# A change to a kernel

A Trainium2 kernel in raw Bass. Each change is traced through the code before it is run; then its result is given, and at the end why.

## The inputs

From the reference program:

~~~python
kernel_name = 'mk_metaformer_d1_conv_nhwc384_r4_dcdbd2'
~~~

The reference program's inputs, by name, type and shape:

~~~text
x: float32 [16, 56, 56, 96]
L0_conv_A: float32 [96, 96]
L0_conv_Bm: float32 [96, 96]
L0_conv_Cm: float32 [96, 96]
L0_conv_ln1_w: float32 [96]
L0_conv_ln1_b: float32 [96]
L0_conv_ln2_w: float32 [96]
L0_conv_ln2_b: float32 [96]
L0_conv_W1: float32 [96, 384]
L0_conv_b1: float32 [384]
L0_conv_W2: float32 [384, 96]
L0_conv_b2: float32 [96]
L0_ffn_gate_w: float32 [96, 4]
L0_ffn_gate_b: float32 [4]
L0_ffn_w1: float32 [4, 96, 384]
L0_ffn_b1: float32 [4, 384]
L0_ffn_w2: float32 [4, 384, 96]
L0_ffn_b2: float32 [4, 96]
~~~

## The kernel

This version passes the check below. Parts that the changes do not touch are left out, as marked.

~~~python
from contextlib import ExitStack
import concourse.bass as bass
from concourse import mybir
F32 = mybir.dt.float32
F32R = mybir.dt.float32r
I32 = mybir.dt.int32
U32 = mybir.dt.uint32
ALU = mybir.AluOpType
ACT = mybir.ActivationFunctionType
AX_X = mybir.AxisListType.X
P = 128
WIN = 7
TILES = WIN * WIN
SUBS = 8
C = 96
TOK = SUBS * P
BANK = 512
HALF_SUBS = SUBS // 2
HID = 384
KB = HID // P
EXPERTS = 4
N = TILES * TOK
EPS_C, EPS_1, EPS_T = 1e-6, 1e-5, 1e-5
COL_B, COL_W1, COL_E = 0, C, C + HID
WCOLS = COL_E + EXPERTS * HID
KR = C + 2
CG = C + EXPERTS
CGX = CG + EXPERTS
COL_X2, COL_BELOW, COL_T, COL_ID = 0, C, C + EXPERTS, 2 * C + EXPERTS
ROW = COL_ID + 1
PAIRS = ((0, 1), (0, 2), (0, 3), (1, 2), (1, 3), (2, 3))
TYPES = len(PAIRS)
BLK = BANK
BSUBS = BLK // P
BLOCKS = N // BLK + TYPES - 1
STRIDE = N + BLK
SPARE = TYPES * STRIDE
SPARE_BLOCKS = TYPES - 1
NOWHERE = float(1 << 20)
E_HI, E_LO, E_DHI, E_DLO, E_B2 = 0, HID, 2 * HID, 2 * HID + KB * C, 2 * HID + 2 * KB * C
EW = E_B2 + 1
EW_PITCH = EW + 1
X_RING = 5
# ... lines 44 to 46 left out
UNITS = 2 * KB
PART_RING = 5
UP_RING = 4
AHEAD = 3
IN_RING = 4
EW_RING = 4
OUT_RING = 3
POS_STEPS = 5
GATE_STEPS = 7
# ... lines 56 to 63 stand in the diff
    return 0 <= t < TILES
def periods():
    return range(-3, TILES + 2)
class Region:
    def __init__(self):
        self.freed = None
    def take(self, pe, sem, value):
        if self.freed is not None:
            pe.wait_ge(*self.freed)
        self.freed = (sem, value)
def build_program(nc, x, up_w, state_w, turned_w, mlp_down_w, down_w, gate_w, up_b, gate_b, down_b, ln_wb, out):
    ctx = ExitStack()
    def sb(name, shape, dt=F32):
        return ctx.enter_context(nc.sbuf_tensor(name, shape, dt))
    def ps(name, shape):
        return ctx.enter_context(nc.psum_tensor(name, shape, F32))
    def sem(name):
        return ctx.enter_context(nc.semaphore(name))
# ... lines 82 to 84 left out
    with ctx:
        turn_ps = ps("turn_ps", [P, TOK])
        mix_ps = ps("mix_ps", [P, TOK])
        up_ps = ps("up_ps", [P, 2, BANK])
        y_ps = ps("y_ps", [P, BANK])
        tok_ps = ps("tok_ps", [P, BANK])
        mix_tok = mix_ps[:, :].rearrange("p (b n) -> p b n", b=2)[:, :, 0:HALF_SUBS * CGX].rearrange(
            "p b (s c) -> p b s c", s=HALF_SUBS)
        tok_y = tok_ps[:, 0:HALF_SUBS * CG].rearrange("p (s c) -> p s c", s=HALF_SUBS)
        w_raw = sb("w_raw", [C, WCOLS])
        w_sc = sb("w_sc", [C, COL_E])
        b_aug = sb("b_aug", [C + 1, CG])
        turned = sb("turned", [C, C + HID])
        w_hi = sb("w_hi", [P, WCOLS - COL_W1], F32R)
        w_lo = sb("w_lo", [P, WCOLS - COL_W1], F32R)
        a_aug = sb("a_aug", [C, CG])
        c_aug = sb("c_aug", [CG, CGX])
        gate_raw = sb("gate_raw", [C, EXPERTS])
        gate_bias = sb("gate_bias", [P, EXPERTS])
        d_mlp = sb("d_mlp", [P, KB, CG])
        d_raw = sb("d_raw", [P, KB * EXPERTS, C])
        d_hi = sb("d_hi", [P, KB * EXPERTS, C], F32R)
# ... lines 107 to 112 stand in the diff
        neg_half = sb("neg_half", [P, 2, SUBS])
        euler = sb("euler", [P, BSUBS * EXPERTS])
        ids0 = sb("ids0", [P, SUBS])
        restart = sb("restart", [P, TYPES, SUBS])
        tau7 = sb("tau7", [P, TYPES + 1])
        steps512 = sb("steps512", [P, TYPES, N // BLK])
        part_no = sb("part_no", [P, 1])
        expert_cols = sb("expert_cols", [P, EXPERTS])
        vec = sb("vec", [P, 3, TYPES + 1])
        pad_rows = sb("pad_rows", [P, BSUBS, ROW])
        x_in = sb("x_in", [P, X_RING, SUBS, C])
        x_n = sb("x_n", [P, 2, SUBS, C])
        x_t = sb("x_t", [C + 1, TOK])
        h_t = sb("h_t", [CG, TOK])
        xr_n = sb("xr_n", [P, SUBS, C])
        x_xr = sb("x_xr", [P, 2, SUBS, CG])
        y_hi = sb("y_hi", [KR, TOK], F32R)
        y_lo = sb("y_lo", [C, TOK], F32R)
        g = sb("g", [P, G_RING, BANK])
        y_sb = sb("y_sb", [CG, 2, BANK])
# ... lines 133 to 135 left out
        var_eps = sb("var_eps", [P, 3, SUBS])
        rstd_r = sb("rstd_r", [P, 2, SUBS])
        rstd_xt = sb("rstd_xt", [P, 2, 2, SUBS])
# ... lines 139 to 142 left out
        score = sb("score", [P, SUBS, EXPERTS])
        top = sb("top", [P, SUBS])
        beaten = sb("beaten", [P, SUBS, EXPERTS, EXPERTS])
# ... lines 146 to 152 stand in the diff
        place_sum = sb("place_sum", [P, SUBS])
        pos = sb("pos", [P, ROW_RING, SUBS], U32)
        found = sb("found", [P, TYPES])
        over = sb("over", [P, TYPES, N // BLK])
        n_blk = sb("n_blk", [P, TYPES + 1])
        last_blk = sb("last_blk", [P, TYPES + 1])
        first_blk = sb("first_blk", [P, TYPES + 1])
        nth = sb("nth", [P, TYPES + 1])
        mine = sb("mine", [P, TYPES + 1])
        picked = sb("picked", [P, 3, TYPES + 1])
# ... lines 163 to 167 left out
        pad_at = sb("pad_at", [1, TYPES], I32)
        ew = sb("ew", [P, EW_RING, EW_PITCH], F32R)
        rows2 = sb("rows2", [P, IN_RING, BSUBS, ROW])
        g_hi = sb("g_hi", [P, PART_RING, BANK], F32R)
        g_lo = sb("g_lo", [P, PART_RING, BANK], F32R)
# ... lines 173 to 178 left out
        inv = sb("inv", [P, BSUBS])
        weight = sb("weight", [P, 2, BSUBS, 2])
        idx = sb("idx", [P, OUT_RING, BSUBS], U32)
# ... lines 182 to 192 stand in the diff
        up_done, down_done, y_turned = sem("up_done"), sem("down_done"), sem("y_turned")
        ranked = sem("ranked")
        x_n_ok, x_t_ok, h_t_ok, y_hi_ok = sem("x_n_ok"), sem("x_t_ok"), sem("h_t_ok"), sem("y_hi_ok")
        gelu_done, y_copied, t_n_ok = sem("gelu_done"), sem("y_copied"), sem("t_n_ok")
        stats_ok = [sem(f"stats_ok{k}") for k in range(3)]
        moment_ok = [sem(f"moment_ok{k}") for k in range(3)]
        dev_ok = sem("dev_ok")
        shift_x_ok, shift_r_ok, shift_t_ok = sem("shift_x_ok"), sem("shift_r_ok"), sem("shift_t_ok")
        xr_n_ok, in_gate_ok, x_xr_ok = sem("xr_n_ok"), sem("in_gate_ok"), sem("x_xr_ok")
        y_lo_ok, x2_ok = sem("y_lo_ok"), sem("x2_ok")
        gate_step, pos_step = sem("gate_step"), sem("pos_step")
        base_set, score_counted = sem("base_set"), sem("score_counted")
        var_ok = [sem(f"var_ok{k}") for k in range(3)]
        rstd_r_ok, rstd_xt_ok = sem("rstd_r_ok"), sem("rstd_xt_ok")
        id_ok = sem("id_ok")
        scattered = [sem(f"scattered{i}") for i in range(ROW_RING)]
        table_step, table_turned, table_ok, pairs_spread, pair_ok = (
            sem(n) for n in ("table_step", "table_turned", "table_ok", "pairs_spread", "pair_ok"))
        spare_set, padded = sem("spare_set"), sem("padded")
        ew_loaded = [sem(f"ew_loaded{i}") for i in range(EW_RING)]
        dw_loaded = [sem(f"dw_loaded{i}") for i in range(EW_RING)]
        rows_loaded = [sem(f"rows_loaded{i}") for i in range(IN_RING)]
        t_turned, t_hi_ok, t_lo_ok = sem("t_turned"), sem("t_hi_ok"), sem("t_lo_ok")
        up2_done, gelu2_done, hi_done, lo_done, down2_done = (
            sem(n) for n in ("up2_done", "gelu2_done", "hi_done", "lo_done", "down2_done"))
        y2_copied, y2_turned, ex_ok, weight_step, weight_ok, combined, idx_ok = (
            sem(n) for n in ("y2_copied", "y2_turned", "ex_ok", "weight_step", "weight_ok", "combined", "idx_ok"))
        stored = [sem(f"stored{i}") for i in range(OUT_RING)]
        block = ctx.enter_context(nc.Block())
        def f(ap):
            return ap.bitcast(F32)
        def half(h):
            return slice(h * BANK, (h + 1) * BANK)
        def sub(s):
            return slice(s * P, (s + 1) * P)
        def up_bank(n):
            return (turn_ps[:, half(0)], turn_ps[:, half(1)], up_ps[:, 0, :], up_ps[:, 1, :])[n % UP_RING]
        def y2_bank(q):
            return mix_ps[0:C, half(q % 2)]
        @block.sync
        def _(sp):
            def load_x(t):
                if t >= X_RING:
# ... lines 236 to 242 stand in the diff
                at = SPARE + i * BLK
# ... lines 244 to 251 stand in the diff
                                (E_DHI, f(d_hi[:, d, :]).rearrange("p k c -> p (k c)")),
# ... lines 253 to 259 stand in the diff
                at = sp.value_load(pad_at[0:1, k:k + 1], min_val=0, max_val=SPARE - BLK)
                sp.dma_start(sorted_rows[bass.ds(at, BLK), :].rearrange("(p s) c -> p (s c)", s=BSUBS),
                             pad_rows[:, :, :].rearrange("p s c -> p (s c)")).then_inc(padded, 16)
            sp.wait_ge(expert_saved, 16 * 5 * EXPERTS)
            sp.wait_ge(spare_set, 16 * SPARE_BLOCKS)
            sp.wait_ge(padded, 16 * TYPES)
            for i in range(ROW_RING):
                sp.wait_ge(scattered[i], 16 * SUBS * len(range(i, TILES, ROW_RING)))
            def load_rows(b):
                if b >= IN_RING:
                    sp.wait_ge(combined, 2 * (b - IN_RING) + 2)
                at = sp.value_load(table[0:1, b:b + 1], min_val=0, max_val=SPARE + (SPARE_BLOCKS - 1) * BLK)
                sp.dma_start(rows2[:, b % IN_RING, :, :].rearrange("p s c -> p (s c)"),
                             sorted_rows[bass.ds(at, BLK), :].rearrange("(p s) c -> p (s c)", s=BSUBS)).then_inc(
                                 rows_loaded[b % IN_RING], 16)
            def expert_at(q):
                b, i = q // 2, q % 2
                return sp.value_load(table[0:1, (1 + i) * P + b:(1 + i) * P + b + 1], min_val=0, max_val=(EXPERTS - 1) * P)
            def load_up(q):
                if q >= EW_RING:
                    sp.wait_ge(up2_done, KB * (q - EW_RING + 1))
                at = expert_at(q)
                sp.dma_start(f(ew[:, q % EW_RING, 0:E_DHI]), expert_w[bass.ds(at, P), 0:E_DHI]).then_inc(ew_loaded[q % EW_RING], 16)
            def load_down(q):
                if q >= EW_RING:
                    sp.wait_ge(y2_copied, q - EW_RING + 1)
                at = expert_at(q)
                sp.dma_start(f(ew[:, q % EW_RING, E_DHI:EW]), expert_w[bass.ds(at, P), E_DHI:EW]).then_inc(
# ... lines 288 to 301 left out
        def _(pool):
            pool.memset(ident[:, :], 0.0).then_inc(const_step, 1)
            pool.memset(ones[:, :], 1.0).then_inc(const_step, 1)
            pool.memset(neg_half[:, :, :], -0.5).then_inc(const_step, 1)
            pool.memset(euler[:, :], 2.718281828459045).then_inc(const_step, 1)
            pool.iota(ids0[:, :], pattern=[[1, SUBS]], base=0, channel_multiplier=SUBS,
                      allow_small_or_imprecise_dtypes=True).then_inc(const_step, 1)
            pool.memset(restart[:, :, :], 1.0).then_inc(const_step, 1)
            pool.iota(tau7[:, :], pattern=[[1, TYPES + 1]], base=0, channel_multiplier=0,
                      allow_small_or_imprecise_dtypes=True).then_inc(const_step, 1)
            pool.iota(steps512[:, :, :], pattern=[[0, TYPES], [BLK, N // BLK]], base=0, channel_multiplier=0,
                      allow_small_or_imprecise_dtypes=True).then_inc(const_step, 1)
            pool.iota(part_no[:, :], pattern=[[1, 1]], base=0, channel_multiplier=1,
                      allow_small_or_imprecise_dtypes=True).then_inc(const_step, 1)
            pool.iota(expert_cols[:, :], pattern=[[P, EXPERTS]], base=0, channel_multiplier=0,
                      allow_small_or_imprecise_dtypes=True).then_inc(const_step, 1)
            pool.memset(pad_rows[:, :, :], 0.0).then_inc(const_step, 1)
            pool.memset(vec[:, :, :], 0.0).then_inc(const_step, 1)
            pool.memset(beaten[:, :, :, :], 0.0).then_inc(const_step, 1)
            pool.wait_ge(const_step, 13)
            pool.affine_select(out=ident[:, :], in_=ident[:, :], compare_op=ALU.not_equal, fill=1.0,
                               base=0, pattern=[[-1, P]], channel_multiplier=1).then_inc(const_step, 1)
            pool.affine_select(out=earlier[:, :], in_=ones[:, :], compare_op=ALU.is_ge, fill=0.0,
                               base=-1, pattern=[[1, P]], channel_multiplier=-1).then_inc(const_step, 1)
            pool.memset(restart[:, :, 0:1], 0.0).then_inc(const_step, 1)
            pool.memset(pad_rows[:, :, COL_ID:ROW], NOWHERE).then_inc(const_step, 1)
            for k, (a, b) in enumerate(PAIRS):
                pool.memset(vec[:, 1, k:k + 1], float(P * a))
                ins = pool.memset(vec[:, 2, k:k + 1], float(P * b))
            ins.then_inc(const_step, 1)
            pool.memset(vec[:, 2, TYPES:TYPES + 1], float(P)).then_inc(const_step, 1)
            pool.tensor_scalar(tau7[:, :], tau7[:, :], float(STRIDE), 0.0, ALU.mult, ALU.add).then_inc(const_step, 1)
            pool.wait_ge(const_step, 20)
            pool.tensor_scalar(base[:, :], tau7[:, 0:TYPES], 1.0, -1.0, ALU.mult, ALU.add).then_inc(const_step, 1)
            pool.wait_ge(const_step, CONSTS)
            def rstd_of_r(t):
                pool.wait_ge(var_ok[LN_R], t + 1)
                if t >= 2:
# ... lines 340 to 345 stand in the diff
                    pool.wait_ge(var_ok[LN_T], t - 3)
                if 2 <= t < TILES + 2:
# ... lines 348 to 354 stand in the diff
                    pool.wait_ge(pos_step, POS_STEPS * (t + 1))
                    pool.wait_ge(t_n_ok, t + 1)
                    pool.tensor_scalar(rows[:, r, :, COL_ID], ids0[:, :], 1.0, float(t * TOK), ALU.mult, ALU.add).then_inc(id_ok, 1)
                    pool.wait_ge(id_ok, t + 1)
                for s in subs:
                    pool.indirect_dma_start(
# ... lines 361 to 372 stand in the diff
                    pool.wait_ge(weight_step, 6 * (b - 2) + 2)
                pool.tensor_tensor(ex[:, b % 2, :, :], euler[:, :].rearrange("p (s e) -> p s e", s=BSUBS),
                                   rows2[:, b % IN_RING, :, COL_BELOW:COL_T], ALU.pow).then_inc(ex_ok, 1)
# ... lines 376 to 388 left out
        @block.scalar
        def _(act):
            act.dma_start(w_raw[:, COL_B:COL_W1], up_w[:, COL_B:COL_W1]).then_inc(first_loaded, 16)
# ... lines 392 to 415 stand in the diff
                    act.wait_ge(shift_x_ok, t + 1)
                    if t >= 2:
                        act.wait_ge(x_turned, t - 1)
                for s in range(part * HALF_SUBS, (part + 1) * HALF_SUBS):
                    ins = act.activation(x_n[:, t % 2, s, :], x_in[:, t % X_RING, s, :], ACT.Identity,
                                         scale=rstd_xt[:, t % 2, 0, s:s + 1], bias=shift_x[:, t % 2, s:s + 1])
# ... lines 422 to 431 left out
            def normalise_rows(t):
                act.wait_ge(shift_t_ok, t + 1)
                for s in range(HALF_SUBS, SUBS):
                    ins = act.activation(rows[:, t % ROW_RING, s, COL_T:COL_ID], rows[:, t % ROW_RING, s, COL_X2:COL_BELOW], ACT.Identity,
                                         scale=rstd_xt[:, t % 2, 1, s:s + 1], bias=shift_t[:, s - HALF_SUBS:s - HALF_SUBS + 1])
                ins.then_inc(t_n_ok, 1)
            def gelu(t, u):
# ... lines 439 to 442 left out
                act.activation(g[:, n % G_RING, :], up_ps[:, n % 2, :], ACT.Gelu).then_inc(gelu_done, 1)
            def copy_y(t, h):
                m = 2 * t + h
                act.wait_ge(down_done, KB * (m + 1))
                if m >= 2:
                    act.wait_ge(y_turned, m - 1)
                if m == 0:
                    act.wait_ge(gate_sums, GATE_SUMS)
                act.activation(y_sb[:, m % 2, :], y_ps[0:CG, :], ACT.Identity, bias=b2_col[0:CG, 0:1]).then_inc(y_copied, 1)
            for p in periods():
                r = p + 1
                if tile(p):
# ... lines 455 to 457 left out
                    act.copy(y_hi[0:C, :], turn_ps[0:C, :]).then_inc(y_hi_ok, 1)
                if tile(p + 2):
                    normalise_x(p + 2, 0)
                if tile(r):
# ... lines 462 to 464 left out
                    act.copy(h_t[:, :], mix_ps[0:CG, :]).then_inc(h_t_ok, 1)
# ... lines 466 to 480 left out
                    gelu(p, 5)
                if tile(p + 2):
                    act.wait_ge(x_turned, p + 3)
# ... lines 484 to 494 stand in the diff
                    act.wait_ge(lo_done, n - G_RING + 1)
                act.activation(g[:, n % G_RING, :], up_bank(n), ACT.Gelu).then_inc(gelu2_done, 1)
            def part_hi(n):
# ... lines 498 to 501 left out
            def t_hi(b):
# ... lines 503 to 505 left out
                act.copy(y_hi[0:C, half(b % 2)], y_ps[0:C, :]).then_inc(t_hi_ok, 1)
            def copy_y2(q):
                act.wait_ge(down2_done, KB * (q + 1))
                if q >= 2:
                    act.wait_ge(y2_turned, q - 1)
                act.activation(y_sb[0:C, q % 2, :], y2_bank(q), ACT.Identity,
                               bias=f(ew[0:C, q % EW_RING, E_B2:E_B2 + 1])).then_inc(y2_copied, 1)
            t_hi(0)
            for n in range(AHEAD):
                gelu2(n)
                part_hi(n)
            for b in range(BLOCKS):
                for u in range(UNITS):
                    n = UNITS * b + u
                    if n + AHEAD < UNITS * BLOCKS:
                        gelu2(n + AHEAD)
                    if u % KB == KB - 1:
                        copy_y2(n // KB)
                    if n + AHEAD < UNITS * BLOCKS:
                        part_hi(n + AHEAD)
                    if u == 0 and b + 1 < BLOCKS:
                        t_hi(b + 1)
        @block.vector
        def _(dve):
            dve.memset(a_aug[:, C:CG], 0.0)
            dve.memset(c_aug[:, :], 0.0)
# ... lines 532 to 562 stand in the diff
                dve.tensor_copy(c_aug[0:C, C:CG], mix_ps[0:C, BANK:BANK + EXPERTS])
# ... lines 564 to 572 stand in the diff
                    ins = dve.bn_stats(stats[:, k, s, :], src(s))
                ins.then_inc(stats_ok[k], 1)
            def variance(k, t, used):
                dve.wait_ge(stats_ok[k], t + 1)
# ... lines 577 to 582 left out
                dve.tensor_scalar(var_eps[:, k, :], moment[:, k, :, 1], LN_SCALE[k], LN_EPS[k], ALU.mult, ALU.add).then_inc(
                    var_ok[k], 1)
            def take_xr(t):
# ... lines 586 to 588 left out
                dve.tensor_tensor(dst[:, :, :, C:CG], mix_tok[:, :, :, CG:CGX],
                                  dev_x[:, t % DEV_RING, :].rearrange("p (b s) -> p b s", b=2).unsqueeze(3).to_broadcast(
                                      [P, 2, HALF_SUBS, EXPERTS]), ALU.mult).then_inc(in_gate_ok, 1)
                dve.tensor_tensor(dst[:, :, :, 0:C], mix_tok[:, :, :, 0:C],
                                  x_in[:, t % X_RING, :, :].rearrange("p (b s) c -> p b s c", b=2), ALU.add)
                dve.wait_ge(in_gate_ok, t + 1)
                dve.tensor_tensor(dst[:, :, :, C:CG], mix_tok[:, :, :, C:CG], dst[:, :, :, C:CG], ALU.add).then_inc(x_xr_ok, 1)
# ... lines 596 to 601 left out
            def shift_of_x(t):
# ... lines 603 to 606 left out
                dve.tensor_tensor(dev_x[:, t % DEV_RING, :], var_eps[:, LN_X, :], rstd_xt[:, t % 2, 0, :], ALU.mult).then_inc(dev_ok, 1)
            def shift_of_rows(t):
                if t >= 1:
                    dve.wait_ge(t_n_ok, t)
                dve.scalar_tensor_tensor(shift_t[:, :], in0=moment[:, LN_T, HALF_SUBS:, 0], scalar=-1.0,
                                         in1=rstd_xt[:, t % 2, 1, HALF_SUBS:], op0=ALU.mult, op1=ALU.mult).then_inc(shift_t_ok, 1)
# ... lines 613 to 623 left out
            def gate(t):
# ... lines 625 to 627 left out
                dve.tensor_tensor(score[:, :, :], rows[:, r, :, COL_BELOW:COL_T],
                                  rstd_xt[:, t % 2, 1, :].unsqueeze(2).to_broadcast([P, SUBS, EXPERTS]), ALU.mult).then_inc(gate_step, 1)
# ... lines 630 to 642 left out
                dve.tensor_tensor(rows[:, r, :, COL_BELOW:COL_T], score[:, :, :],
                                  top[:, :].unsqueeze(2).to_broadcast([P, SUBS, EXPERTS]), ALU.subtract).then_inc(gate_step, 1)
# ... lines 645 to 650 left out
                for e in range(EXPERTS - 1):
                    n = EXPERTS - 1 - e
                    ins = dve.tensor_tensor(of_pair[:, k:k + n, :].rearrange("p k s -> p s k"), kept[:, :, e + 1:],
                                            kept[:, :, e:e + 1].to_broadcast([P, SUBS, n]), ALU.mult)
# ... lines 655 to 659 left out
                dve.tensor_tensor_scan(count[:, :, :].rearrange("p k s -> p (k s)"), restart[:, :, :].rearrange("p k s -> p (k s)"),
                                       of_pair[:, :, :].rearrange("p k s -> p (k s)"), 0.0, ALU.mult, ALU.add).then_inc(score_counted, 1)
            def positions(t):
                def after(n):
                    dve.wait_ge(pos_step, POS_STEPS * t + n)
                dve.wait_ge(ranked, t + 1)
                if t >= 1:
                    dve.wait_ge(base_set, t)
# ... lines 668 to 674 stand in the diff
                after(3)
                dve.tensor_reduce(place_sum[:, :], place[:, :, :].rearrange("p k s -> p s k"), AX_X, ALU.add).then_inc(pos_step, 1)
                after(4)
                dve.tensor_copy(pos[:, t % ROW_RING, :], place_sum[:, :]).then_inc(pos_step, 1)
            for p in periods():
                r = p + 1
                if tile(p):
                    dve.wait_ge(y_hi_ok, p + 1)
                    dve.tensor_tensor(y_lo[:, :], turn_ps[0:C, :], f(y_hi[0:C, :]), ALU.subtract).then_inc(y_lo_ok, 1)
                if tile(p - 1):
# ... lines 685 to 687 left out
                    variance(LN_T, p - 1, (rstd_xt_ok, p + 3))
                if tile(p + 3):
                    t = p + 3
                    dve.wait_ge(x_loaded[t % X_RING], 16 * (t // X_RING + 1))
# ... lines 692 to 701 stand in the diff
                    variance(LN_R, r, (rstd_r_ok, r))
                    take_xr(r)
                    shift_of_r(r)
                if tile(p - 2):
                    positions(p - 2)
                if tile(p):
                    add_x2(p, 0)
                if tile(p + 3) or tile(p - 1):
# ... lines 710 to 715 stand in the diff
                    normalise_rows(p - 1)
            def after(n):
                dve.wait_ge(table_step, n)
            def wide(ap, shape):
                return ap.to_broadcast(shape)
            dve.wait_ge(base_set, TILES)
            dve.wait_ge(const_step, CONSTS)
            dve.memset(n_blk[:, TYPES:], float(BLOCKS))
            dve.tensor_tensor(found[:, :], base[:, :], tau7[:, 0:TYPES], ALU.subtract).then_inc(table_step, 1)
            dve.tensor_scalar(pad_at[:, :], base[0:1, :], 1.0, None, ALU.add).then_inc(table_ok, 1)
            after(1)
            dve.scalar_tensor_tensor(over[:, :, :], in0=wide(found[:, :].unsqueeze(2), [P, TYPES, N // BLK]), scalar=1.0,
                                     in1=steps512[:, :, :], op0=ALU.add, op1=ALU.is_gt).then_inc(table_step, 1)
            after(2)
            dve.tensor_reduce(n_blk[:, 0:TYPES], over[:, :, :], AX_X, ALU.add).then_inc(table_step, 1)
            after(3)
            dve.tensor_tensor_scan(last_blk[:, :], ones[:, 0:TYPES + 1], n_blk[:, :], 0.0, ALU.mult, ALU.add).then_inc(table_step, 1)
            after(4)
            dve.tensor_tensor(first_blk[:, :], last_blk[:, :], n_blk[:, :], ALU.subtract).then_inc(table_step, 1)
# ... lines 735 to 750 left out
            dve.tensor_tensor(pair_1h[:, :, :], wide(expert_cols[:, :].unsqueeze(1), [P, 2, EXPERTS]),
                              wide(blk[:, 1:3].unsqueeze(2), [P, 2, EXPERTS]), ALU.is_equal).then_inc(table_step, 1)
# ... lines 753 to 756 left out
            def part_lo(n):
                dve.wait_ge(hi_done, n + 1)
                dve.tensor_tensor(g_lo[:, n % PART_RING, :], g[:, n % G_RING, :], f(g_hi[:, n % PART_RING, :]),
                                  ALU.subtract).then_inc(lo_done, 1)
            def t_lo(b):
                dve.wait_ge(t_hi_ok, b + 1)
                dve.tensor_tensor(y_lo[:, half(b % 2)], y_ps[0:C, :], f(y_hi[0:C, half(b % 2)]), ALU.subtract).then_inc(t_lo_ok, 1)
            def weights(b):
# ... lines 765 to 768 left out
                dve.tensor_tensor(both[:, :, :, :], wide(e.unsqueeze(2), [P, BSUBS, 2, EXPERTS]),
                                  wide(pair_of[:, b, :, :].unsqueeze(1), [P, BSUBS, 2, EXPERTS]), ALU.mult).then_inc(weight_step, 1)
# ... lines 771 to 781 left out
                dve.tensor_tensor(weight[:, b % 2, :, :], e_pair[:, :, :], wide(inv[:, :].unsqueeze(2), [P, BSUBS, 2]),
# ... lines 783 to 787 left out
            def combine(q):
# ... lines 789 to 795 left out
                dve.wait_ge(y2_turned, q + 1)
                for s in range(BSUBS):
                    ins = dve.scalar_tensor_tensor(dst[:, s, :], in0=tok_ps[:, s * C:(s + 1) * C],
# ... lines 799 to 812 stand in the diff
                    n = UNITS * b + u
                    if u == 1 and b >= 1:
                        combine(2 * b - 1)
# ... lines 816 to 820 left out
                    if n + AHEAD < UNITS * BLOCKS:
                        part_lo(n + AHEAD)
                    if u == 0 and b + 1 < BLOCKS:
                        t_lo(b + 1)
            combine(2 * BLOCKS - 1)
        @block.tensor
        def _(pe):
            turn, tok = Region(), Region()
            pe.wait_ge(first_loaded, 16 * FIRST_LOADS)
            pe.matmul(turn_ps[0:1, 0:C], ln_col[:, 1:2], w_raw[:, COL_B:COL_W1], start=True, stop=True)
            turn.take(pe, prep, 4)
# ... lines 832 to 847 stand in the diff
                return ins
            def up(t, u):
                n, h, k = UNITS * t + u, u // KB, u % KB
# ... lines 851 to 857 stand in the diff
                pe.matmul(up_ps[:, n % 2, :], w_hi[0:KR, c], y_hi[:, half(h)], start=True, stop=False)
                pe.matmul(up_ps[:, n % 2, :], w_hi[0:C, c], y_lo[:, half(h)], start=False, stop=False)
                pe.matmul(up_ps[:, n % 2, :], w_lo[0:C, c], y_hi[0:C, half(h)], start=False, stop=True).then_inc(up_done, 1)
            def down(t, u):
                n, m, k = UNITS * t + u, 2 * t + u // KB, u % KB
# ... lines 863 to 865 left out
                pe.matmul(y_ps[0:CG, :], d_mlp[:, k, :], g[:, n % G_RING, :], start=(k == 0), stop=(k == KB - 1)).then_inc(
                    down_done, 1)
            def turn_y(t, h):
# ... lines 869 to 871 left out
                for s in range(HALF_SUBS):
                    ins = pe.transpose(tok_y[:, s, :], y_sb[:, m % 2, sub(s)], ident[0:CG, 0:CG])
                ins.then_inc(y_turned, 1)
            def from_state(r):
                if r == 0:
                    pe.wait_ge(gate_sums, GATE_SUMS)
                if r >= 1:
# ... lines 879 to 881 left out
                    for h in range(2):
                        pe.matmul(mix_ps[0:CG, half(h)], a_aug[:, :], h_t[0:C, half(h)], start=True, stop=False)
            def from_input(r):
                pe.wait_ge(x_t_ok, r + 1)
                if r == 0:
                    pe.wait_ge(bias_rows, 48)
                for h in range(2):
                    ins = pe.matmul(mix_ps[0:CG, half(h)], b_aug[:, :], x_t[:, half(h)], start=(r == 0), stop=True)
                ins.then_inc(h_summed, 1)
            def sum_xr(r):
                pe.wait_ge(h_t_ok, r + 1)
                for s in range(SUBS):
                    ins = pe.matmul(mix_tok[:, s // HALF_SUBS, s % HALF_SUBS, :], h_t[:, sub(s)], c_aug[:, :], start=True, stop=True)
                ins.then_inc(xr_summed, 1)
            for p in periods():
# ... lines 897 to 899 left out
                    from_input(r)
                if tile(p):
                    up(p, 0)
# ... lines 903 to 911 stand in the diff
                if tile(p):
                    down(p, 0)
                    up(p, 2)
                    down(p, 1)
# ... lines 916 to 927 stand in the diff
                    down(p, 5)
                if tile(r):
                    turn.take(pe, y_lo_ok, r + 1)
# ... lines 931 to 942 left out
            pe.matmul(mix_ps[:, 0:n], ones[:, :], each[:, 0:n], start=True, stop=True)
            pe.matmul(mix_ps[:, BANK:BANK + n], ones[:, :], each[:, n:], start=True, stop=True).then_inc(pairs_spread, 1)
# ... lines 945 to 951 left out
            def up2(n):
# ... lines 953 to 956 left out
                if k == 0:
                    pe.wait_ge(ew_loaded[(n // KB) % EW_RING], 16 * (n // KB // EW_RING + 1))
                if n >= UP_RING:
                    pe.wait_ge(gelu2_done, n - UP_RING + 1)
                t_hi, t_lo = y_hi[:, half(b % 2)], y_lo[:, half(b % 2)]
# ... lines 962 to 965 left out
            def down2(n):
# ... lines 967 to 977 left out
                pe.matmul(y2_bank(q), hi, g_lo[:, part, :], start=False, stop=(k == KB - 1)).then_inc(down2_done, 1)
# ... lines 979 to 1035 left out
~~~

## The check

Each version is built for the chip and then run in the instruction-level simulator with its race detector on. The run must end, and the outputs must be finite and agree with the reference within bounds. A version can fail by a data race, a semaphore race, a deadlock, NaN or inf, wrong values, a read of memory that it has not written, or a refusal by the build. The simulator fills memory that was never written with NaN and refuses most reads of bytes that still belong to an earlier tile.

## Change 1, to the kernel above

~~~diff
--- before.py
+++ after.py
@@ -56,8 +56,8 @@
 LN_R, LN_X, LN_T = 0, 1, 2
 LN_SCALE = (1.0, 1.0 + EPS_1, 1.0)
 LN_EPS = (EPS_1, EPS_C * EPS_1, EPS_T)
-FIRST_LOADS, MLP_LOADS, LATER_LOADS = 8, 3, 2
-PREP_STEPS = 9
+FIRST_LOADS, GATE_LOADS, MLP_LOADS, LATER_LOADS = 4, 4, 3, 2
+X_FIRST = 2
 GATE_SUMS = 4
 CONSTS = 21
 def tile(t):
@@ -107,6 +107,8 @@
         d_lo = sb("d_lo", [P, KB * EXPERTS, C], F32R)
         b2_col = sb("b2_col", [P, 1 + EXPERTS])
         ln_col = sb("ln_col", [C, 4])
+        earlier_r = sb("earlier_r", [P, P], F32R)
+        ones_r = sb("ones_r", [P, P], F32R)
         ident = sb("ident", [P, P])
         earlier = sb("earlier", [P, P])
         ones = sb("ones", [P, P])
@@ -146,7 +148,7 @@
         rank = sb("rank", [P, SUBS, EXPERTS])
         kept = sb("kept", [P, SUBS, EXPERTS])
         of_pair = sb("of_pair", [P, TYPES, SUBS])
-        count = sb("count", [P, TYPES, SUBS])
+        count = sb("count", [P, TYPES, SUBS], F32R)
         base = sb("base", [P, TYPES])
         offset = sb("offset", [P, TYPES])
         place = sb("place", [P, TYPES, SUBS])
@@ -182,11 +184,12 @@
         out_sb = sb("out_sb", [P, OUT_RING, BSUBS, C])
         b_row = rows[0:1, :, :, :].rearrange("p a s c -> p (a s c)")[:, 0:WCOLS]
         b_hi, b_lo = (ap[0:1, :, :].rearrange("p a n -> p (a n)")[:, 0:WCOLS - COL_W1] for ap in (g_hi, g_lo))
-        first_loaded, later_loaded = sem("first_loaded"), sem("later_loaded")
+        first_loaded, gate_loaded, later_loaded = sem("first_loaded"), sem("gate_loaded"), sem("later_loaded")
         x_loaded = [sem(f"x_loaded{i}") for i in range(X_RING)]
         const_step = sem("const_step")
         ones_set = sem("ones_set")
-        prep, act_prep, later_prep = sem("prep"), sem("act_prep"), sem("later_prep")
+        zeroed, rank_ones = sem("zeroed"), sem("rank_ones")
+        prep, act_prep, later_prep, later_rows = sem("prep"), sem("act_prep"), sem("later_prep"), sem("later_rows")
         bias_sums, bias_rows, gate_sums = sem("bias_sums"), sem("bias_rows"), sem("gate_sums")
         expert_saved, mlp_loaded = sem("expert_saved"), sem("mlp_loaded")
         x_turned, h_summed, xr_summed, xr_turned = (sem(n) for n in ("x_turned", "h_summed", "xr_summed", "xr_turned"))
@@ -236,7 +239,15 @@
                     sp.wait_ge(x_xr_ok, t - X_RING + 1)
                 sp.dma_start(x_in[:, t % X_RING, :, :].rearrange("p s c -> p (s c)"), x[t, :, :]).then_inc(
                     x_loaded[t % X_RING], 16)
-            for t in range(X_RING):
+            for t in range(X_FIRST):
+                load_x(t)
+            sp.wait_ge(prep, 3)
+            sp.dma_start(b_aug[C:C + 1, 0:C], b_row[:, COL_B:COL_W1]).then_inc(bias_rows, 16)
+            sp.wait_ge(zeroed, 2)
+            sp.wait_ge(prep, 7)
+            sp.dma_start(f(w_hi[C:C + 1, 0:HID]), f(b_hi[:, 0:HID])).then_inc(bias_rows, 16)
+            sp.dma_start(f(w_hi[C + 1:KR, 0:HID]), f(b_lo[:, 0:HID])).then_inc(bias_rows, 16)
+            for t in range(X_FIRST, X_RING):
                 load_x(t)
             sp.wait_ge(const_step, CONSTS)
             for i in range(SPARE_BLOCKS):
@@ -244,8 +255,11 @@
                 sp.dma_start(sorted_rows[at:at + BLK, :].rearrange("(p s) c -> p (s c)", s=BSUBS),
                              pad_rows[:, :, :].rearrange("p s c -> p (s c)")).then_inc(spare_set, 16)
             sp.wait_ge(later_prep, 2)
-            sp.wait_ge(act_prep, 2)
-            sp.wait_ge(bias_rows, 48)
+            sp.dma_start(f(w_hi[C:C + 1, HID:]), f(b_hi[:, HID:])).then_inc(later_rows, 16)
+            sp.dma_start(f(w_hi[C + 1:KR, HID:]), f(b_lo[:, HID:])).then_inc(later_rows, 16)
+            load_x(X_RING)
+            sp.wait_ge(later_prep, 4)
+            sp.wait_ge(later_rows, 32)
             for e in range(EXPERTS):
                 r, c, d = slice(e * P, (e + 1) * P), slice(HID * (1 + e), HID * (2 + e)), slice(KB * e, KB * (e + 1))
                 for at, src in ((E_HI, f(w_hi[:, c])), (E_LO, f(w_lo[:, c])),
@@ -253,7 +267,7 @@
                                 (E_DLO, f(d_lo[:, d, :]).rearrange("p k c -> p (k c)")), (E_B2, b2_col[:, 1 + e:2 + e])):
                     sp.dma_start(expert_w[r, at:at + src.shape[-1]], src,
                                  allow_slow_non_contiguous=at == E_B2).then_inc(expert_saved, 16)
-            for t in range(X_RING, TILES):
+            for t in range(X_RING + 1, TILES):
                 load_x(t)
             sp.wait_ge(table_ok, 2)
             for k in range(TYPES):
@@ -340,6 +354,7 @@
                     pool.wait_ge(xr_n_ok, t - 1)
                 pool.tensor_tensor(rstd_r[:, t % 2, :], var_eps[:, LN_R, :], neg_half[:, 0, :], ALU.pow).then_inc(rstd_r_ok, 1)
             def rstd_of_x_and_t(t):
+                which = slice(0 if tile(t) else 1, 2 if tile(t - 4) else 1)
                 if tile(t):
                     pool.wait_ge(var_ok[LN_X], t + 1)
                 if tile(t - 4):
@@ -348,7 +363,8 @@
                     pool.wait_ge(x_n_ok, t - 1)
                 if tile(t - 6):
                     pool.wait_ge(t_n_ok, t - 5)
-                pool.tensor_tensor(rstd_xt[:, t % 2, :, :], var_eps[:, LN_X:, :], neg_half[:, :, :], ALU.pow).then_inc(rstd_xt_ok, 1)
+                pool.tensor_tensor(rstd_xt[:, t % 2, which, :], var_eps[:, 1 + which.start:1 + which.stop, :],
+                                   neg_half[:, which, :], ALU.pow).then_inc(rstd_xt_ok, 1)
             def scatter(t, subs):
                 r = t % ROW_RING
                 if subs[0] == 0:
@@ -361,12 +377,18 @@
                         out=sorted_rows[:, :], out_offset=bass.IndirectOffsetOnAxis(ap=pos[:, r, s:s + 1], axis=0),
                         in_=rows[:, r, s, :], in_offset=None).then_inc(scattered[r], 16)
             for p in periods():
+                if tile(p + 3) or tile(p - 1):
+                    rstd_of_x_and_t(p + 3)
                 if tile(p + 1):
                     rstd_of_r(p + 1)
-                if tile(p + 3) or tile(p - 1):
-                    rstd_of_x_and_t(p + 3)
                 if tile(p - 2):
                     scatter(p - 2, range(SUBS))
+                if p == -3:
+                    pool.wait_ge(rstd_xt_ok, 1)
+                    pool.memset(f(w_hi[C:P, :]), 0.0).then_inc(zeroed, 1)
+                    pool.memset(f(w_lo[C:P, :]), 0.0).then_inc(zeroed, 1)
+                    pool.memset(f(y_hi[C:KR, :]), 1.0).then_inc(zeroed, 1)
+                    pool.wait_ge(zeroed, 3)
             def powers(b):
                 pool.wait_ge(rows_loaded[b % IN_RING], 16 * (b // IN_RING + 1))
                 if b >= 2:
@@ -392,24 +414,22 @@
             act.dma_start(ln_col[:, :], ln_wb[:, :]).then_inc(first_loaded, 16)
             act.dma_start(w_raw[:, COL_W1:COL_E], up_w[:, COL_W1:COL_E]).then_inc(first_loaded, 16)
             act.dma_start(b_row[:, COL_W1:], up_b[:, :]).then_inc(first_loaded, 16)
-            act.dma_start(gate_raw[:, :], gate_w[:, :]).then_inc(first_loaded, 16)
-            act.dma_start(turned[:, :], turned_w[:, :]).then_inc(first_loaded, 16)
+            act.dma_start(gate_raw[:, :], gate_w[:, :]).then_inc(gate_loaded, 16)
+            act.dma_start(turned[:, :], turned_w[:, :]).then_inc(gate_loaded, 16)
             act.wait_ge(ones_set, 1)
-            act.dma_start(a_aug[:, 0:C], state_w[:, 0:C]).then_inc(first_loaded, 16)
-            act.dma_start(c_aug[0:C, 0:C], state_w[:, C:]).then_inc(first_loaded, 16)
+            act.dma_start(a_aug[:, 0:C], state_w[:, 0:C]).then_inc(gate_loaded, 16)
+            act.dma_start(c_aug[0:C, 0:C], state_w[:, C:]).then_inc(gate_loaded, 16)
             act.dma_start(b2_col[0:C, :], down_b[:, :]).then_inc(mlp_loaded, 16)
             act.dma_start(d_mlp[:, :, 0:C], mlp_down_w.rearrange("(s p) c -> p s c", p=P)).then_inc(mlp_loaded, 16)
             act.dma_start(gate_bias[:, :], gate_b[:, :]).then_inc(mlp_loaded, 16)
-            act.dma_start(w_raw[:, COL_E:], up_w[:, COL_E:]).then_inc(later_loaded, 16)
-            act.dma_start(d_raw[:, :, :], down_w.rearrange("(s p) c -> p s c", p=P)).then_inc(later_loaded, 16)
-            def biases():
-                act.wait_ge(prep, PREP_STEPS)
-                act.dma_start(b_aug[C:C + 1, 0:C], b_row[:, COL_B:COL_W1]).then_inc(bias_rows, 16)
-                act.dma_start(f(w_hi[C:C + 1, :]), f(b_hi)).then_inc(bias_rows, 16)
-                act.dma_start(f(w_hi[C + 1:KR, :]), f(b_lo)).then_inc(bias_rows, 16)
-            def expert_parts():
+            act.activation(y_sb[0:C, 0, 0:EXPERTS], a_aug[:, C:CG], ACT.Gelu)
+            def load_experts():
+                act.dma_start(w_raw[:, COL_E:], up_w[:, COL_E:]).then_inc(later_loaded, 16)
+                act.dma_start(d_raw[:, :, :], down_w.rearrange("(s p) c -> p s c", p=P)).then_inc(later_loaded, 16)
+            def expert_up_parts():
                 act.wait_ge(later_loaded, 16 * LATER_LOADS)
                 act.copy(w_hi[0:C, HID:], w_raw[:, COL_E:]).then_inc(act_prep, 1)
+            def expert_down_parts():
                 act.copy(d_hi[:, :, :], d_raw[:, :, :]).then_inc(act_prep, 1)
             def normalise_x(t, part):
                 if part == 0:
@@ -484,11 +504,14 @@
                     if p + 2 >= 1:
                         act.wait_ge(h_summed, p + 2)
                     act.copy(x_t[0:C, :], turn_ps[0:C, :]).then_inc(x_t_ok, 1)
-                if p == -3:
-                    biases()
-                    expert_parts()
                 if tile(p):
                     copy_y(p, 1)
+                if p == -2:
+                    load_experts()
+                if p == 0:
+                    expert_up_parts()
+                if p == 1:
+                    expert_down_parts()
             def gelu2(n):
                 act.wait_ge(up2_done, n + 1)
                 if n >= G_RING:
@@ -532,31 +555,29 @@
             dve.memset(b2_col[C:P, :], 0.0).then_inc(ones_set, 1)
             dve.memset(b_aug[C:C + 1, :], 0.0).then_inc(ones_set, 1)
             dve.memset(var_eps[:, :, :], 1.0).then_inc(ones_set, 1)
-            dve.memset(f(w_hi[C:P, :]), 0.0).then_inc(ones_set, 1)
-            dve.memset(f(w_lo[C:P, :]), 0.0).then_inc(ones_set, 1)
             dve.memset(x_t[C:C + 1, :], 1.0).then_inc(ones_set, 1)
-            dve.memset(f(y_hi[C:KR, :]), 1.0).then_inc(ones_set, 1)
-            def first_weights():
+            def scaled_weights():
                 dve.wait_ge(first_loaded, 16 * FIRST_LOADS)
                 dve.tensor_scalar(b_aug[0:C, 0:C], w_raw[:, COL_B:COL_W1], ln_col[:, 0:1], None, ALU.mult).then_inc(prep, 1)
                 dve.tensor_scalar(w_sc[:, COL_W1:], w_raw[:, COL_W1:COL_E], ln_col[:, 2:3], None, ALU.mult).then_inc(prep, 1)
+            def first_weights():
+                dve.wait_ge(ones_set, 4)
                 dve.wait_ge(bias_sums, 1)
                 dve.tensor_copy(b_row[:, COL_B:COL_W1], turn_ps[0:1, 0:C]).then_inc(prep, 1)
                 dve.tensor_tensor(b_row[:, COL_W1:COL_E], turn_ps[0:1, BANK:BANK + HID], b_row[:, COL_W1:COL_E],
                                   ALU.add).then_inc(prep, 1)
-                dve.wait_ge(prep, 4)
-                dve.tensor_copy(b_hi, b_row[:, COL_W1:]).then_inc(prep, 1)
                 dve.tensor_copy(w_hi[0:C, 0:HID], w_sc[:, COL_W1:]).then_inc(prep, 1)
+                dve.wait_ge(prep, 5)
+                dve.tensor_copy(b_hi[:, 0:HID], b_row[:, COL_W1:COL_E]).then_inc(prep, 1)
                 dve.wait_ge(prep, 6)
-                dve.tensor_tensor(b_lo, b_row[:, COL_W1:], f(b_hi), ALU.subtract).then_inc(prep, 1)
+                dve.tensor_tensor(b_lo[:, 0:HID], b_row[:, COL_W1:COL_E], f(b_hi[:, 0:HID]), ALU.subtract).then_inc(prep, 1)
                 dve.tensor_tensor(w_lo[0:C, 0:HID], w_sc[:, COL_W1:], f(w_hi[0:C, 0:HID]), ALU.subtract).then_inc(prep, 1)
-                dve.wait_ge(ones_set, 7)
-                dve.wait_ge(const_step, CONSTS)
-                dve.tensor_copy(vec[:, 0, :], tau7[:, :]).then_inc(prep, 1)
             def centred_weights():
+                dve.wait_ge(gate_loaded, 16 * GATE_LOADS)
                 dve.wait_ge(gate_sums, 1)
                 dve.scalar_tensor_tensor(b_aug[0:C, C:CG], in0=mix_ps[0:C, 0:EXPERTS], scalar=-1.0 / C, in1=gate_raw[:, :],
                                          op0=ALU.mult, op1=ALU.add).then_inc(gate_sums, 1)
+            def gate_columns():
                 dve.wait_ge(gate_sums, 3)
                 dve.wait_ge(mlp_loaded, 16 * MLP_LOADS)
                 dve.tensor_copy(c_aug[C:CG, CG:CGX], ident[C:CG, C:CG])
@@ -564,9 +585,21 @@
                 dve.tensor_copy(b2_col[C:CG, 0:1], mix_ps[C:CG, BANK + (1 + KB) * EXPERTS:BANK + (1 + KB) * EXPERTS + 1])
                 dve.tensor_copy(d_mlp[:, :, C:CG], mix_ps[:, BANK + EXPERTS:BANK + (1 + KB) * EXPERTS].rearrange(
                     "p (k e) -> p k e", k=KB)).then_inc(gate_sums, 1)
-            def later_weights():
+            def rank_weights():
+                dve.wait_ge(const_step, CONSTS)
+                dve.tensor_copy(earlier_r[:, :], earlier[:, :]).then_inc(rank_ones, 1)
+                dve.tensor_copy(ones_r[:, :], ones[:, :]).then_inc(rank_ones, 1)
+                dve.tensor_copy(vec[:, 0, :], tau7[:, :])
+            def expert_biases():
+                dve.tensor_copy(b_hi[:, HID:], b_row[:, COL_E:]).then_inc(later_prep, 1)
+                dve.wait_ge(later_prep, 1)
+                dve.tensor_tensor(b_lo[:, HID:], b_row[:, COL_E:], f(b_hi[:, HID:]), ALU.subtract).then_inc(later_prep, 1)
+            def expert_up_lows():
+                dve.wait_ge(act_prep, 1)
+                dve.wait_ge(zeroed, 3)
+                dve.tensor_tensor(w_lo[0:C, HID:], w_raw[:, COL_E:], f(w_hi[0:C, HID:]), ALU.subtract).then_inc(later_prep, 1)
+            def expert_down_lows():
                 dve.wait_ge(act_prep, 2)
-                dve.tensor_tensor(w_lo[0:C, HID:], w_raw[:, COL_E:], f(w_hi[0:C, HID:]), ALU.subtract).then_inc(later_prep, 1)
                 dve.tensor_tensor(d_lo[:, :, :], d_raw[:, :, :], f(d_hi[:, :, :]), ALU.subtract).then_inc(later_prep, 1)
             def in_stats(k, t, src):
                 for s in range(SUBS):
@@ -668,7 +701,7 @@
                 dve.tensor_tensor(offset[:, :], tok_ps[:, 0:TYPES], base[:, :], ALU.add).then_inc(pos_step, 1)
                 after(1)
                 dve.tensor_tensor(base[:, :], tok_ps[:, TYPES:2 * TYPES], base[:, :], ALU.add).then_inc(base_set, 1)
-                dve.tensor_tensor(place[:, :, :], count[:, :, :], offset[:, :].unsqueeze(2).to_broadcast([P, TYPES, SUBS]),
+                dve.tensor_tensor(place[:, :, :], f(count[:, :, :]), offset[:, :].unsqueeze(2).to_broadcast([P, TYPES, SUBS]),
                                   ALU.add).then_inc(pos_step, 1)
                 after(2)
                 dve.tensor_tensor(place[:, :, :], place[:, :, :], of_pair[:, :, :], ALU.mult).then_inc(pos_step, 1)
@@ -692,10 +725,11 @@
                     in_stats(LN_X, t, lambda s: x_in[:, t % X_RING, s, :])
                     variance(LN_X, t, (rstd_xt_ok, t))
                 if p == -3:
+                    scaled_weights()
                     first_weights()
-                    centred_weights()
-                if p == -1:
-                    later_weights()
+                if p == -2:
+                    gate_columns()
+                    rank_weights()
                 if tile(r):
                     dve.wait_ge(xr_summed, r + 1)
                     in_stats(LN_R, r, lambda s: mix_tok[:, s // HALF_SUBS, s % HALF_SUBS, 0:C])
@@ -710,6 +744,14 @@
                     dve.wait_ge(rstd_xt_ok, p + 4)
                 if tile(p + 3):
                     shift_of_x(p + 3)
+                if p == -3:
+                    centred_weights()
+                if p == -1:
+                    expert_biases()
+                if p == 1:
+                    expert_up_lows()
+                if p == 2:
+                    expert_down_lows()
                 if tile(p - 1):
                     shift_of_rows(p - 1)
                     gate(p - 1)
@@ -799,14 +841,14 @@
                                                    scalar=weight[:, b % 2, s, i:i + 1], in1=src[:, s, :],
                                                    op0=ALU.mult, op1=ALU.add)
                 ins.then_inc(combined, 1)
-            t_lo(0)
-            for n in range(AHEAD):
-                part_lo(n)
             dve.wait_ge(pairs_spread, 1)
             dve.tensor_copy(pair_of[:, :, :, :].rearrange("p b a e -> p (b a e)")[:, 0:(BLOCKS + 1) * EXPERTS],
                             mix_ps[:, 0:(BLOCKS + 1) * EXPERTS]).then_inc(pair_ok, 1)
             dve.tensor_copy(pair_of[:, :, :, :].rearrange("p b a e -> p (b a e)")[:, (BLOCKS + 1) * EXPERTS:],
                             mix_ps[:, BANK:BANK + (BLOCKS + 1) * EXPERTS]).then_inc(pair_ok, 1)
+            t_lo(0)
+            for n in range(AHEAD):
+                part_lo(n)
             dve.wait_ge(pair_ok, 2)
             for b in range(BLOCKS):
                 for u in range(UNITS):
@@ -832,16 +874,18 @@
             pe.matmul(turn_ps[0:1, BANK:BANK + HID], ln_col[:, 3:4], w_raw[:, COL_W1:COL_E],
                       start=True, stop=True).then_inc(bias_sums, 1)
             pe.wait_ge(const_step, CONSTS)
+            pe.wait_ge(gate_loaded, 16 * GATE_LOADS)
             pe.matmul(mix_ps[0:C, 0:EXPERTS], ones[0:C, 0:C], gate_raw[:, :], start=True, stop=True).then_inc(gate_sums, 1)
-            pe.wait_ge(gate_sums, 2)
-            pe.wait_ge(mlp_loaded, 16 * MLP_LOADS)
-            gw = b_aug[0:C, C:CG]
-            at = lambda n: slice(BANK + n * EXPERTS, BANK + (n + 1) * EXPERTS)
-            pe.matmul(mix_ps[0:C, at(0)], turned[:, 0:C], gw, start=True, stop=True)
-            for k in range(KB):
-                pe.matmul(mix_ps[:, at(1 + k)], turned[:, C + k * P:C + (k + 1) * P], gw, start=True, stop=True)
-            pe.matmul(mix_ps[0:CG, BANK + (1 + KB) * EXPERTS:BANK + (1 + KB) * EXPERTS + 1], b_aug[0:C, :], b2_col[0:C, 0:1],
-                      start=True, stop=True).then_inc(gate_sums, 1)
+            def gate_products():
+                pe.wait_ge(gate_sums, 2)
+                pe.wait_ge(mlp_loaded, 16 * MLP_LOADS)
+                gw = b_aug[0:C, C:CG]
+                at = lambda n: slice(BANK + n * EXPERTS, BANK + (n + 1) * EXPERTS)
+                pe.matmul(mix_ps[0:C, at(0)], turned[:, 0:C], gw, start=True, stop=True)
+                for k in range(KB):
+                    pe.matmul(mix_ps[:, at(1 + k)], turned[:, C + k * P:C + (k + 1) * P], gw, start=True, stop=True)
+                pe.matmul(mix_ps[0:CG, BANK + (1 + KB) * EXPERTS:BANK + (1 + KB) * EXPERTS + 1], b_aug[0:C, :], b2_col[0:C, 0:1],
+                          start=True, stop=True).then_inc(gate_sums, 1)
             def to_channels(src):
                 for s in range(SUBS):
                     ins = pe.transpose(turn_ps[0:C, sub(s)], src[:, s, :], ident[:, :])
@@ -851,7 +895,8 @@
                 if u == 0:
                     pe.wait_ge(y_lo_ok, t + 1)
                 if n == 0:
-                    pe.wait_ge(bias_rows, 48)
+                    pe.wait_ge(prep, 8)
+                    pe.wait_ge(zeroed, 3)
                 if n >= 2:
                     pe.wait_ge(gelu_done, n - 1)
                 c = sub(k)
@@ -903,9 +948,10 @@
                     up(p, 1)
                 if tile(p - 2):
                     tok.take(pe, base_set, p - 1)
+                    pe.wait_ge(rank_ones, 2)
                     pe.wait_ge(score_counted, p - 1)
-                    pe.matmul(tok_ps[:, 0:TYPES], earlier[:, :], count[:, :, SUBS - 1], start=True, stop=True)
-                    pe.matmul(tok_ps[:, TYPES:2 * TYPES], ones[:, :], count[:, :, SUBS - 1], start=True, stop=True).then_inc(
+                    pe.matmul(tok_ps[:, 0:TYPES], earlier_r[:, :], count[:, :, SUBS - 1], start=True, stop=True)
+                    pe.matmul(tok_ps[:, TYPES:2 * TYPES], ones_r[:, :], count[:, :, SUBS - 1], start=True, stop=True).then_inc(
                         ranked, 1)
                 if tile(r):
                     sum_xr(r)
@@ -916,12 +962,14 @@
                     up(p, 3)
                     down(p, 2)
                     up(p, 4)
+                    up(p, 5)
                     down(p, 3)
-                    up(p, 5)
                 if tile(p + 2):
                     turn.take(pe, x_t_ok, p + 3)
                     pe.wait_ge(x_n_ok, p + 3)
                     to_channels(x_n[:, (p + 2) % 2, :, :]).then_inc(x_turned, 1)
+                if p == -2:
+                    gate_products()
                 if tile(p):
                     turn_y(p, 0)
                     down(p, 4)
~~~

### Trace

1. Inventory, in diff order.
- Constants: FIRST_LOADS 8 to 4, GATE_LOADS 4, X_FIRST 2, PREP_STEPS removed.
- New `earlier_r` and `ones_r` [128,128] F32R; `count` becomes F32R.
- New semaphores `gate_loaded`, `zeroed`, `rank_ones`, `later_rows`.
- SP: x loads split 2/3/1/rest; bias-row DMAs move here, split at HID.
- Pool: `rstd_xt` sliced by `which`, X/T before R, three memsets arrive at p=-3.
- ACT: loads re-labelled, dummy Gelu into `y_sb`, expert loads at p=-2, copies at p=0 and p=1.
- DVE: weight preparation cut into pieces over p=-3..2; tail order swapped.
- PE: `gate_products` at p=-2, rank matmuls in F32R, `up(p,5)` before `down(p,3)`.

2. Load counts. `first_loaded` receives w_raw B, ln_col, w_raw W1 and b_row: 4, or 64. `gate_loaded` receives gate_raw, turned, a_aug and c_aug: 64. Every wait asks for the full total, so no partial DMA count is used. a_aug and c_aug are DMA'd after `act.wait_ge(ones_set, 1)`, whose increment follows both of their memsets on DVE.

3. `ones_set` now counts b2_col 1, b_aug 2, var_eps 3, x_t 4. `dve.wait_ge(ones_set, 4)` is reachable. The b_aug bias-row DMA waits prep 3, issued after that wait, so memset and DMA on `b_aug[C:C+1]` are ordered.

4. `prep` values: b_aug 1, w_sc 2, b_row B 3, b_row W1 4, w_hi 5, b_hi 6, b_lo 7, w_lo 8. `turn.take(pe, prep, 4)` still means that both turn_ps reads are over. b_hi waits 5, past both b_row writes; b_lo waits 6, covering b_hi and w_hi. SP waits 7 before DMA of b_hi/b_lo. PE waits 8 before `up(0,0)`. The numbering holds.

5. Could SP and DVE lock at the start? SP issues x0 and x1, then waits prep 3. DVE at p=-3 needs x_loaded[0], computes variance, then runs `scaled_weights`; PE gives bias_sums after first_loaded alone. prep 3 needs neither x2 nor anything that SP issues after its wait for it. `zeroed` 2 needs Pool's rstd of tile 0, which needs var_ok[LN_X] 1, issued before the weights. SP then loads x2..x4; DVE first needs x2 at p=-1. No cycle.

6. Later SP waits. later_prep 2 comes at the end of DVE p=-1. `load_x(5)` waits x_xr_ok 1, from `take_xr(0)` earlier in that period. DVE p=2 needs x5, already issued. later_prep 3 comes at p=1 after act_prep 1 (end of ACT p=0), and 4 in p=2 after act_prep 2 (end of ACT p=1). x6 is first needed at p=3 on DVE, after later_prep 4. ACT p=1 depends on DVE only up to p=1: normalise_xr(2) needs shift_r_ok 3, which comes ahead of expert_up_lows, and expert_up_lows waits only for ACT p=0 and zeroed 3. The chain advances.

7. Does the delayed bias read meet overwritten bytes? b_row is rows partition 0, 2016 floats: slot 0 (1576) and 440 of slot 1. The first row write is `add_x2(0,0)` at DVE p=0; `expert_biases` reads b_row at DVE p=-1, and DVE's wait for stats_ok[LN_X] 4 at p=0, raised by DVE work issued after that read, stands between them. The SP DMA from b_row[:,0:96] is over once bias_rows is 48, which PE awaits in `from_input(0)`, ahead of the y_turned behind add_x2. b_hi/b_lo sit in g_hi/g_lo, written only in the expert phase, after SP has waited later_rows 32. Both aliases are safe.

8. Padding rows. Pool memsets w_hi and w_lo at partitions 96..127 and y_hi at 96..97; ACT and DVE write 0..95. The w_hi row DMAs follow zeroed 2. Pool memset is an ordinary SBUF write. `up(0,0)` waits zeroed 3 and has passed bias_rows 48 at p=-1. The saves of whole w_lo columns follow later_prep 4, after DVE's zeroed 3. Each reader has a writer and an order.

9. `which`: t=0..3 gives (0,1); t=4..48 gives (0,2); t=49..52 gives (1,2). The var_eps slice is 1:2, 1:3 or 2:3, equal in length to the neg_half slice. Shift_of_x reads index 0; gate and shift_of_rows read index 1 of slot t%2, written with t+4, same parity. No unwritten half is read. Pool's new order needs var_ok[LN_X] before var_ok[LN_R], the order DVE makes them. Its x_n_ok and t_n_ok waits name tiles from earlier periods.

10. Gate chain. PE gives gate_sums 1, DVE 2 at the end of p=-3, PE 3 at the end of p=-2, DVE 4 in p=-2. DVE p=-2 blocks on 3; PE reaches it after x_n_ok 1, which needs shift_x_ok 1 from DVE p=-3. `from_state(0)` waits 4 before from_input overwrites mix_ps. DVE's bank-0 read has ended before products go to bank 1, by gate_sums 2. This closes without conflict.

11. Dummy Gelu: a_aug[:,96:100] holds memset zeros, ordered by ones_set 1; the DMA fills columns 0:96. The y_sb write is later overwritten by ACT itself. Output [96,4] matches.

12. Swap of up 5 and down 3. `up(p,5)` waits for gelu 3. At that point down 0..2 are issued, and gelu 3's ring wait is n-G_RING+1, satisfied by three downs for any ring of at least one. Bank 1 of up_ps was last read by that gelu 3. copy_y(p,0) needs down 2, also issued. No stall.

13. Rank matmul: earlier_r, ones_r and count are all F32R; count comes from a scan writing F32R, with integers up to 8. Masks are 0/1, sums at most 1024, so reduced multiplication precision loses nothing. Output is 6 fp32 columns at 0 and 6. The count operand steps 8 elements; the Trainium skill does not forbid that for this dtype. Whether the builder objects to a scan into F32R is not shown. `rank_ones` 2 precedes the first use at p=2, and `f(count)` restores F32 for place.

14. The vec copy has no increment, but DVE later waits later_prep 1, raised by the next piece of work after it. The table readers lie far beyond that.

15. Tail: pair_of copies now precede t_lo(0). PE's pairs_spread matmul is placed before the up2 definitions, and its printed input is `each`. Some surrounding lines are left out, but the printed order needs no t_lo first. pair_ok still reaches 2.

16. Space: the two new tensors add 1 KiB per partition. Ring sizes are left out, so no total can be formed.

17. Weighing: no fault found. The riskiest new access is the late b_row read over the rows ring, closed by `if p == -1: expert_biases()` preceding add_x2(0,0) on DVE with the wait for stats_ok[LN_X] 4 between them. Residual risk lies in the F32R scan and stepped operand, and in unseen space. The forecast is a pass.

Verdict before the run: it passes the check (chance of passing: 80 in 100).

### Result

The version failed with a data race.

~~~text
RaceCondition: Single-core race (core 0)
READ(w_sc) without proper synchronization with prior op WRITE(w_sc) which is DVE instruction #25, but this READ is only synchronized with DVE instructions through #22.
Prior Instruction I-19461 : DVE TensorScalarPtr out=[dt.float32@w_sc_set+96:[[480, 96], [1, 384]]] in=[dt.float32@w_raw_set+96:[[2016, 96], [1, 384]], dt.float32@ln_col_set+2:[[4, 96], [1, 1]]] op0=AluOpType.mult reverse0=False op1=AluOpType.bypass reverse1=False apply_transpose=False is_tensor_scalar_addr=False is_scalar_tensor_tensor=False is_tensor_tensor_scan=False negate_second_output=False  update:S[prep]++1
Current Instruction I-19466 : DVE TensorCopy out=[dt.float32r@w_hi_set:[[1920, 96], [1, 384]]] in=[dt.float32@w_sc_set+96:[[480, 96], [1, 384]]]  update:S[prep]++1
~~~

## Trying a fix

The message names two DVE instructions: the write of `w_sc`, #25, in `scaled_weights`, and the copy into `w_hi[0:C, 0:HID]` that reads it, synchronized with DVE only through #22. The write raises `prep` to 2. Before the change, `dve.wait_ge(prep, 4)` stood ahead of that copy and counted the write. The diff removes it, moves the copy up to become increment 5, and puts `dve.wait_ge(prep, 5)` behind it. The wait on `bias_sums` concerns PE, and `ones_set` 4 the earlier memsets, so neither covers #25; queue order does not make the read safe. A wait for at least `prep` 2 after the write is needed. `prep` 4 just before the copy restores the old wait and counts every increment issued so far. The b_hi, b_lo and w_lo reads already have counting waits.

~~~diff
--- before.py
+++ after.py
@@ -567,4 +567,5 @@
                 dve.tensor_tensor(b_row[:, COL_W1:COL_E], turn_ps[0:1, BANK:BANK + HID], b_row[:, COL_W1:COL_E],
                                   ALU.add).then_inc(prep, 1)
+                dve.wait_ge(prep, 4)
                 dve.tensor_copy(w_hi[0:C, 0:HID], w_sc[:, COL_W1:]).then_inc(prep, 1)
                 dve.wait_ge(prep, 5)
~~~

The four increments counted are all issued by DVE before the new wait, so it is reachable and orders the `w_sc` write before the copy. No increment is added: `prep` still ends at 8 and the waits for 3, 4, 5, 6, 7 and 8 keep their meaning. No space changes. The remaining risk is a later fault that the early stop hid, such as in the `zeroed` counts, the F32R rank matmuls or left-out lines; a pass is likelier. Chance of passing: 79 in 100.

The patched version passed the check.

The run confirms that the added order removes the reported race and that no other fault shows in the simulator; the patched version was not run on a chip. The patch cures the fault but orders more than the read needs. The `w_hi` copy now also waits for the two `b_row` writes, whose bytes it does not read. `dve.wait_ge(prep, 2)` at the top of `first_weights` would suffice by the printed code.

## Why change 1 failed

The deciding rule comes from the message and from the Trainium skill's Vector engine page: a same-engine read-after-write on DVE is not safe by issue order, and takes a completion wait that counts the write or an explicit drain. Before the change the wait for 4 gave that order. The page measured stale data for consecutive ops and found that one intervening DVE op removed it; two `b_row` ops intervene here, so chip harm is unclear.

The trace in hindsight. Step 4 went wrong in its conclusion. Its counts are right, and "b_lo waits 6, covering b_hi and w_hi" is true, but "The numbering holds" does not show that every read is ordered. It matched waits with increments, but never asked which wait stood before the `w_hi` copy. Queue order between DVE write and read was in effect assumed.

The diff showed the gap: `-                dve.wait_ge(prep, 4)` came before the old copy, while `+                dve.wait_ge(prep, 5)` comes after the new one. Step 1 reported the preparation as "cut into pieces" and listed no removed wait. Listing the operands of prep 2 and prep 5 would have found `w_sc` in both with no wait on `prep` between.

Step 17's "no fault found" and its forecast of a pass were therefore false. It named the late `b_row` read in `expert_biases` as the riskiest access. Its residual doubts were the F32R scan, the stepped operand and space; the patched version passed with all three unchanged.

To carry over. When same-queue Vector work is reordered around a wait, list for each moved instruction the producer of every input and find a completion wait that counts the producer, or an explicit drain, that stands between it and the moved instruction; a wait whose value the moved instruction itself raises cannot serve.
